# A change to a kernel

A Trainium2 kernel in raw Bass. Each change is traced through the code before it is run; then its result is given, and at the end why.

## The inputs

From the reference program:

~~~python
kernel_name = 'mk_macaron_d2_jaxref_r8_be6ae6'
~~~

The reference program's inputs, by name, type and shape:

~~~text
L0_attn_x: float32 [16, 512, 128]
L0_attn_WQ: float32 [128, 128]
L0_attn_WK: float32 [128, 128]
L0_attn_WV: float32 [128, 128]
L0_ffn_Wg: float32 [128, 8]
L0_ffn_bg: float32 [8]
L0_ffn_W1: float32 [8, 128, 512]
L0_ffn_b1: float32 [8, 512]
L0_ffn_W2: float32 [8, 512, 128]
L0_ffn_b2: float32 [8, 128]
L1_attn_W_in: float32 [512, 128]
L1_attn_conv_w1: float32 [256, 4]
L1_attn_conv_b1: float32 [256]
L1_attn_conv_w2: float32 [256, 4]
L1_attn_conv_b2: float32 [256]
L1_attn_conv_gates: float32 [2]
L1_attn_W_x: float32 [96, 256]
L1_attn_W_dt: float32 [256, 64]
L1_attn_b_dt: float32 [256]
L1_attn_A_log: float32 [256, 16]
L1_attn_D_param: float32 [256]
L1_attn_W_out: float32 [128, 256]
L1_ffn_gate_w: float32 [128, 8]
L1_ffn_w1: float32 [8, 128, 512]
L1_ffn_b1: float32 [8, 512]
L1_ffn_w2: float32 [8, 512, 128]
L1_ffn_b2: float32 [8, 128]
L1_ffn_gamma: float32 [128]
L1_ffn_beta: float32 [128]
~~~

## The kernel

This version passes the check below. Parts that the changes do not touch are left out, as marked.

~~~python
import concourse.bass as bass
from concourse import mybir
from contextlib import ExitStack
F32 = mybir.dt.float32
BF16 = mybir.dt.bfloat16
I32 = mybir.dt.int32
U32 = mybir.dt.uint32
ALU = mybir.AluOpType
ACT = mybir.ActivationFunctionType
AX = mybir.AxisListType
P = 128
BATCH, SEQ, D = 16, 512, 128
TOKENS = BATCH * SEQ
TILES = TOKENS // P
SEQ_TILES = SEQ // P
EXPERTS, TOPK, HIDDEN = 8, 2, 512
FT = HIDDEN // P
BLOCK = 256
BANK = 512
RING = 4
CAPACITY = -(-12 * TOKENS * TOPK // (10 * EXPERTS))
NBLK = TOKENS * TOPK // BLOCK + EXPERTS
REGION = 2 * TOKENS + BLOCK
DUMP = EXPERTS * REGION
ROW = D + 1 + TOPK
NOWHERE = TOPK * TOKENS
SPREAD = BLOCK // P
SIGN = EXPERTS
BASE = SIGN + TOPK * EXPERTS
MIDDLE = BASE + TOPK * EXPERTS
EIGHT = MIDDLE + EXPERTS
NUMBER = EIGHT + EXPERTS
SMALL = NUMBER + NBLK
PACK = HIDDEN + FT * D + FT
EPS = 1e-5
NEG = -1e30
SCALE = D ** -0.5
INNER, STATES, RANK, TAPS = 256, 16, 64, 4
DT = INNER // P
PAD = 2 * (TAPS - 1)
class Chain:
    def __init__(self, eng, sem):
        self.eng, self.sem, self.n, self.base = eng, sem, 0, None
    def turn(self, i, per, turns):
        self.base, self.start, self.per, self.turns = i * per, self.n, per, turns
    def leave(self):
        assert self.n - self.start == self.per, (self.n - self.start, self.per)
        self.n = self.start + self.per * self.turns
        self.base = None
    def link(self, ins):
        ins.then_inc(self.sem, 1)
        self.n += 1
        at = self.n
        yield
        self.eng.wait_ge(self.sem, at if self.base is None else self.base + at)
    def __call__(self, ins):
        straight(self.link(ins))
def straight(*parts):
    for part in parts:
        for _ in part:
            pass
def then(*parts):
    for part in parts:
        yield from part
def weave(*parts):
# ... lines 66 to 85 left out
class Stage:
    def __init__(self, nc, name):
        self.nc, self.name, self.ctx, self.sems = nc, name, ExitStack(), []
    def sem(self, n):
        self.sems.append(self.nc.alloc_semaphore(f"{self.name}_{n}"))
        return self.sems[-1]
    def sb(self, n, shape, dtype=F32):
        return self.ctx.enter_context(self.nc.sbuf_tensor(f"{self.name}_{n}", shape, dtype))
# ... lines 94 to 107 left out
def sequences(eng, body, chain=None, links=0, steps=BATCH, tail=1):
    turns = (steps - 3 - tail) // 2
    for s in range(3):
        body(s, s % 2, s // 2, s == 0, False)
    with eng.Fori(0, turns) as i:
        if chain is not None:
            chain.turn(i, links, turns)
        body(i * 2 + 3, 1, i + 1, False, False)
        body(i * 2 + 4, 0, i + 2, False, False)
        if chain is not None:
            chain.leave()
    for s in range(steps - tail, steps):
        body(s, s % 2, s // 2, False, s == steps - 1)
class Norm:
    def __init__(self, st, k, name, double=False, tiles=SEQ_TILES, cut=None):
        self.k, self.w, self.cut = k, 2 if double else 1, cut or (lambda s: (s * tiles, tiles))
        self.asked, self.logged, self.rooted, self.begun = (st.sem(f"{name}_{n}") for n in ("asked", "logged", "rooted", "begun"))
        self.stats = st.sb(f"{name}_stats", [P, tiles, 6])
        self.scaled = st.sem(f"{name}_scaled")
        self.mean, self.odd, self.var, self.shift, self.back = (st.sb(f"{name}_{n}", [P, tiles]) for n in ("mean", "odd", "var", "shift", "back"))
        self.shifted, self.root, self.newton, self.rstd = (st.sb(f"{name}_{n}", [P, self.w, tiles]) for n in ("shifted", "root", "newton", "rstd"))
    def dve_stats(self, nc, chain, s):
        chain.eng.sem_inc(self.begun, 1)
# ... lines 131 to 134 left out
        yield from chain.link(last)
        nc.vector.tensor_tensor(m, st[:, :, 1], st[:, :, 4], ALU.add)
        nc.vector.tensor_tensor(v, st[:, :, 2], st[:, :, 5], ALU.add)
        yield from chain.link(nc.vector.tensor_tensor(o, st[:, :, 1], st[:, :, 4], ALU.subtract))
        nc.vector.tensor_scalar(m, m, 0.5, None, ALU.mult)
        yield from chain.link(nc.vector.scalar_tensor_tensor(out=o, in0=o, scalar=0.25, in1=o, op0=ALU.mult, op1=ALU.mult))
        yield from chain.link(nc.vector.scalar_tensor_tensor(out=v, in0=v, scalar=1.0 / D, in1=o, op0=ALU.mult, op1=ALU.add))
# ... lines 142 to 145 left out
    def act_root(self, nc, act, s):
# ... lines 147 to 150 left out
        nc.scalar.activation(self.root[:, :, 0:T], self.root[:, :, 0:T], ACT.Exp, scale=-0.5).then_inc(self.rooted, 1)
    def dve_finish(self, nc, dve, chain, s):
# ... lines 153 to 155 left out
        yield from chain.link(nc.vector.scalar_tensor_tensor(out=newton, in0=root, scalar=-0.5, in1=root, op0=ALU.mult, op1=ALU.mult))
        yield from chain.link(nc.vector.tensor_tensor(newton, newton, shifted, ALU.mult))
        yield from chain.link(nc.vector.scalar_tensor_tensor(out=rstd, in0=newton, scalar=1.5, in1=root, op0=ALU.add, op1=ALU.mult))
# ... lines 159 to 161 left out
    def act_apply(self, nc, act, out, s):
        t0, T = self.cut(s)
        act.wait_ge(self.scaled, s + 1)
        for j in range(T):
            last = nc.scalar.activation(out[:, j, 0:D], rows_of(self.k.X, t0 + j), ACT.Identity, bias=self.shift[:, j:j + 1], scale=self.rstd[:, self.w - 1, j:j + 1])
        return last
class Router:
    def __init__(self, st, k, first, psT, psL, psP, sizes=None):
# ... lines 170 to 174 left out
        self.normed, self.flipped, self.turned, self.scored, self.centred = map(st.sem, ("r_normed", "r_flipped", "r_turned", "r_scored", "r_centred"))
        self.exped, self.chosen, self.placed, self.rowed, self.taken = map(st.sem, ("r_exped", "r_chosen", "r_placed", "r_rowed", "r_taken"))
        self.scattered = [st.sem(f"r_scattered{i}") for i in range(1 if self.whole else 2)]
        self.zeroed, self.tabled, self.counted = st.sem("r_zeroed"), st.sem("r_tabled"), st.sem("r_counted")
        self.xn = st.sb("r_xn", places + [ROW])
        self.xnT = st.sb("r_xnT", [P, T * P])
        self.L, self.prob, self.work = (st.sb(f"r_{n}", [P, T, EXPERTS]) for n in ("L", "prob", "work"))
        self.top, self.inv = st.sb("r_top", [P, T]), st.sb("r_inv", [P, T])
# ... lines 183 to 189 left out
    def cut(self, s):
        return (sum(self.sizes[:s]), self.sizes[s]) if self.whole else (s * self.tiles, self.tiles)
# ... lines 192 to 202 left out
    def dve_0(self, nc, dve, chain, s, b, turn):
        k, n = self.k, self.norm
        t0, T = self.cut(s)
        yield from n.dve_finish(nc, dve, chain, s)
        last = n.dve_scales(nc, s)
        if not self.first:
            yield from chain.link(nc.vector.scalar_tensor_tensor(out=n.back[:, 0:T], in0=n.mean[:, 0:T], scalar=-0.5, in1=n.rstd[:, 0, 0:T], op0=ALU.mult, op1=ALU.mult))
# ... lines 210 to 220 left out
    def act_back(self, nc, act, s):
        n = self.norm
        t0, T = self.cut(s)
        for j in range(T):
            x = rows_of(self.k.X, t0 + j)
            nc.scalar.activation(x, x, ACT.Identity, bias=n.back[:, j:j + 1], scale=n.rstd[:, 0, j:j + 1])
# ... lines 227 to 232 left out
    def pe_1b(self, nc, pe, s, b):
# ... lines 234 to 237 left out
        last.then_inc(self.scored, 1)
    def act_1(self, nc, act, s, b):
        n = self.cut(s)[1] * P
        act.wait_ge(self.flipped, s + 1)
        if self.first:
            nc.scalar.activation(self.xnT[:, 0:n], self.psT(b)[:, 0:n], ACT.Copy).then_inc(self.turned, 1)
        else:
            nc.scalar.activation(self.xnT[:, 0:n], self.psT(b)[:, 0:n], ACT.Identity, scale=self.k.gamma[:, :], bias=self.k.beta[:, :]).then_inc(self.turned, 1)
# ... lines 246 to 249 left out
    def dve_2a(self, nc, dve, chain, s, b):
        T = self.cut(s)[1]
        L, top, src = self.L[:, 0:T, :], self.top[:, 0:T], self.psL(b)[:, 0:T * EXPERTS].rearrange("p (t e) -> p t e", t=T)
        dve.wait_ge(self.scored, s + 1)
        if self.first:
            yield from chain.link(nc.vector.tensor_tensor(L, src, self.k.bg[:, :].rearrange("p (a e) -> p a e", a=1).to_broadcast([P, T, EXPERTS]), ALU.add))
            src = L
        yield from chain.link(nc.vector.tensor_reduce(top, src, AX.X, ALU.max))
        nc.vector.tensor_tensor(L, src, self.wide(top, T), ALU.subtract).then_inc(self.centred, 1)
    def act_2(self, nc, act, s):
        T = self.cut(s)[1]
        act.wait_ge(self.centred, s + 1)
        nc.scalar.activation(self.prob[:, 0:T, :], self.L[:, 0:T, :], ACT.Exp).then_inc(self.exped, 1)
    def dve_2b(self, nc, dve, chain, s, b):
        T = self.cut(s)[1]
        k, prob, work, hot, top, inv = self.k, self.prob[:, 0:T, :], self.work[:, 0:T, :], self.hot[:, 0:T, :], self.top[:, 0:T], self.inv[:, 0:T]
        rank = k.small[:, 0:EXPERTS].rearrange("p (a e) -> p a e", a=1).to_broadcast([P, T, EXPERTS])
        dve.wait_ge(self.exped, s + 1)
        for c in range(TOPK):
            h, pv = hot[:, :, c * EXPERTS:(c + 1) * EXPERTS], self.pv[:, c, 0:T]
            yield from chain.link(nc.vector.tensor_reduce(pv, prob, AX.X, ALU.max))
            yield from chain.link(nc.vector.tensor_tensor(work, prob, self.wide(pv, T), ALU.is_equal))
            yield from chain.link(nc.vector.tensor_tensor(work, work, rank, ALU.mult))
            yield from chain.link(nc.vector.tensor_reduce(top, work, AX.X, ALU.max))
            yield from chain.link(nc.vector.tensor_tensor(h, work, self.wide(top, T), ALU.is_equal))
            if c == 0:
                yield from chain.link(nc.vector.scalar_tensor_tensor(out=prob, in0=h, scalar=-4.0, in1=prob, op0=ALU.mult, op1=ALU.add))
        nc.vector.tensor_tensor(self.hot_bf[:, 0:T, :], hot, self.all4(k.small[:, SIGN:SIGN + TOPK * EXPERTS], T), ALU.mult).then_inc(self.chosen, 1)
        yield from chain.link(nc.vector.tensor_tensor(inv, self.pv[:, 0, 0:T], self.pv[:, 1, 0:T], ALU.add))
        yield from chain.link(nc.vector.reciprocal(inv, inv))
# ... lines 280 to 290 left out
    def dve_2c(self, nc, dve, chain, s, b):
# ... lines 292 to 294 left out
        yield from chain.link(nc.vector.tensor_tensor(pos, psP[:, 0:T * W].rearrange("p (t c) -> p t c", t=T), self.all4(self.run[:, :], T), ALU.add))
        nc.vector.tensor_tensor(self.run[:, :], psP[:, T * W:(T + 1) * W], self.run[:, :], ALU.add).then_inc(self.counted, 1)
        yield from chain.link(nc.vector.tensor_tensor(pos, pos, self.hot[:, 0:T, :], ALU.mult))
        yield from chain.link(nc.vector.tensor_reduce(row, pos.rearrange("p t (c e) -> p t c e", c=TOPK), AX.X, ALU.add))
# ... lines 299 to 301 left out
    def links(self):
        return (3, 2, 11 + 2, 3) if self.first else (3 + 1, 1, 11 + 2, 3)
# ... lines 304 to 308 left out
    def pool_one(self, pool, s, b, i):
        if i == 0:
            pool.wait_ge(self.rowed, s + 1)
            pool.sem_inc(self.taken, 1)
        pool.indirect_dma_start(out=self.k.xslots[:, :], out_offset=bass.IndirectOffsetOnAxis(ap=self.ids(s, b)[:, i:i + 1].bitcast(U32), axis=0),
                                in_=self.rows(s, b)[:, i // 2, :], in_offset=None, bounds_check=self.last_row, oob_is_err=False).then_inc(self.scattered[0 if self.whole else b], 16)
    def dve_tables(self, nc, dve, chain, st):
        k, E = self.k, EXPERTS
        names = "n1 start length nblk end before ones".split()
        n1, start, length, nblk, end, before, ones = (st.sb(f"r_{n}", [P, E]) for n in names)
        count_i = st.sb("r_count_i", [P, E], I32)
        owner, late = (st.sb(f"r_{n}", [P, NBLK, E]) for n in ("owner", "late"))
        of_block, row_f = st.sb("r_of_block", [P, NBLK]), st.sb("r_row_f", [P, NBLK])
        middle = k.small[:, MIDDLE:MIDDLE + E]
        per_block = lambda v: v.rearrange("p (a e) -> p a e", a=1).to_broadcast([P, NBLK, E])
        number = k.small[:, NUMBER:NUMBER + NBLK]
        numbers = number.rearrange("p (n a) -> p n a", a=1).to_broadcast([P, NBLK, E])
        counts = st.sb("r_counts", [P, TOPK * E])
        first_n, second_n = counts[:, 0:E], counts[:, E:2 * E]
        chain(nc.vector.tensor_tensor(counts[:, :], self.run[:, :], k.small[:, BASE:BASE + TOPK * E], ALU.subtract))
        chain(nc.vector.tensor_tensor(counts[:, :], counts[:, :], k.small[:, SIGN:SIGN + TOPK * E], ALU.mult))
# ... lines 330 to 336 left out
        chain(nc.vector.tensor_tensor(start[:, :], middle, n1[:, :], ALU.subtract))
# ... lines 338 to 344 left out
        chain(nc.vector.tensor_tensor(before[:, :], end[:, :], nblk[:, :], ALU.subtract))
# ... lines 346 to 359 left out
        chain(nc.vector.tensor_tensor(k.middle[:, :], of_block[:, :], row_f[:, :], ALU.subtract))
        chain(nc.vector.tensor_tensor(late[:, :, :], owner[:, :, :], per_block(k.small[:, EIGHT:EIGHT + E]), ALU.mult))
# ... lines 362 to 369 left out
    def sp_pads(self, nc, sp, empty, cleared):
        sp.wait_ge(self.tabled, 1)
        sp.wait_ge(cleared, 1)
# ... lines 373 to 375 left out
        for r in at:
            sp.dma_start(self.k.xslots[bass.ds(r, BLOCK), :].rearrange("(p r) d -> p (r d)", p=P), empty).then_inc(self.zeroed, 16)
# ... lines 378 to 380 left out
def clear_rows(nc, rows):
    rows = rows.rearrange("p (r d) -> p r d", d=ROW)
# ... lines 383 to 385 left out
class Take:
    def __init__(self, st, k, source, tiles=SEQ_TILES, cut=None):
        self.k, self.source, self.cut = k, source, cut or (lambda s: (s * tiles, tiles))
        self.arrived = [st.sem(f"t_arrived{i}") for i in range(2)]
        self.taken, self.summed = st.sem("t_taken"), st.sem("t_summed")
# ... lines 391 to 397 left out
    def pe(self, nc, pe, s, b, turn, out):
# ... lines 399 to 405 left out
        last.then_inc(self.summed, 1)
    def dve_sum(self, nc, dve, s, total):
        t0, T = self.cut(s)
        x = self.k.X[:, bass.ds(t0, T), :]
        dve.wait_ge(self.summed, s + 1)
        nc.vector.tensor_tensor(x, x, total[:, 0:T * D].rearrange("p (a d) -> p a d", a=T), ALU.add).then_inc(self.taken, 1)
        dve.wait_ge(self.taken, s + 1)
    def dve(self, nc, dve, chain, s, b, turn):
# ... lines 414 to 416 left out
        for c in range(TOPK):
            yield from chain.link(nc.vector.tensor_tensor(x, x, self.store[:, b, 0:T, c * D:(c + 1) * D], ALU.add))
        dve.sem_inc(self.taken, 1)
STEPS = [SEQ_TILES, SEQ_TILES] + [2 * SEQ_TILES] * (TILES // SEQ_TILES // 2 - 1)
def route_stage(nc, k, name, source, first, x=None, here=(), blank=(), w=None):
    with Stage(nc, name) as st:
        st.sems.extend(here)
        psT, psL, psP = st.pb("psT", [P, 2 * SEQ_TILES * P]), st.pb("psL", [P, 2, BANK]), st.pb("psP", [P, BANK])
        R = Router(st, k, first, lambda b: psT[:, :], lambda b: psL[:, b % 2, :], lambda b: psP[:, :], STEPS)
        G = Take(st, k, source, max(STEPS), R.cut) if source is not None else None
        psG = st.pb("psG", [P, 2 * SEQ_TILES * D]) if G else None
        empty = st.sb("empty", [P, SPREAD * ROW])
        blanked, linked, cleared, loaded, gated, exped = map(st.sem, ("blanked", "linked", "cleared", "loaded", "gated", "exped"))
# ... lines 430 to 436 left out
        def _(dve):
# ... lines 438 to 440 left out
            clear_rows(nc, empty[:, :]).then_inc(cleared, 1)
# ... lines 442 to 459 left out
            if w:
# ... lines 461 to 467 left out
                nc.vector.tensor_scalar(k.gates[:, :], k.gates[:, :], gmax[:, :], None, ALU.subtract).then_inc(gated, 1)
                dve.wait_ge(exped, 2)
# ... lines 470 to 476 left out
        def _(act):
# ... lines 478 to 487 left out
            if w:
                act.wait_ge(loaded, 7 * 16)
                nc.scalar.activation(k.A[:, :, :], k.col[:, :, 4:], ACT.Exp).then_inc(exped, 1)
                act.wait_ge(gated, 1)
                nc.scalar.activation(k.gates[:, :], k.gates[:, :], ACT.Exp).then_inc(exped, 1)
# ... lines 493 to 513 left out
        def _(sp):
# ... lines 515 to 521 left out
            if blank:
                sp.wait_ge(cleared, 1)
# ... lines 524 to 529 left out
            R.sp_pads(nc, sp, empty[:, :], cleared)
            if blank:
                sp.wait_ge(blanked, 16 * len(blank))
def end_stage(nc, k, source, out):
    with Stage(nc, "end") as st:
        G = Take(st, k, source)
        linked, added, saved = st.sem("linked"), st.sem("added"), st.sem("saved")
        block = st.block()
        @block.vector
        def _(dve):
            chain = Chain(dve, linked)
            def one(s, b, turn, first, last):
                straight(G.dve(nc, dve, chain, s, b, turn))
                dve.sem_inc(added, 1)
            sequences(dve, one, chain, 2 * TOPK)
# ... lines 545 to 549 left out
        def _(act):
            for s in range(BATCH):
                act.wait_ge(added, s + 1)
                act.dma_start(out[s * SEQ:(s + 1) * SEQ, :].rearrange("(t p) d -> p t d", p=P), k.X[:, s * 4:s * 4 + 4, :]).then_inc(saved, 16)
            act.wait_ge(saved, BATCH * 16)
def load_rows(eng, k, x, here, s):
    t0, T = sum(STEPS[:s]), STEPS[s]
    eng.dma_start(k.X[:, t0:t0 + T, :], x[t0 * P:(t0 + T) * P, :].rearrange("(t p) d -> p t d", p=P)).then_inc(here[s], 16)
def load_stage(nc, k, x, here, consts, l0_bg, gate_w, gamma, beta):
    with Stage(nc, "load") as st:
        loaded, zeroed, cleared = map(st.sem, ("loaded", "zeroed", "cleared"))
        empty = st.sb("empty", [P, SPREAD * ROW])
        token_i, slot_i = st.sb("token_i", [P, TILES], I32), st.sb("slot_i", [P, SPREAD], I32)
        raw = st.sb("raw", [P, 3 * P])
        counted = st.sem("counted")
        block = st.block()
        @block.gpsimd
        def _(pool):
            nc.gpsimd.iota(token_i[:, :], pattern=[[TOPK * P, TILES]], base=0, channel_multiplier=TOPK)
            nc.gpsimd.iota(slot_i[:, :], pattern=[[1, SPREAD]], base=0, channel_multiplier=SPREAD).then_inc(counted, 1)
        @block.sync
        def _(sp):
            wide = lambda v: v.rearrange("(a e) -> a e", a=1)
            for dst, src in ((raw[:, :], consts[:, P:4 * P]), (k.ident[:, :], consts[:, 0:P]), (k.small[:, :], consts[:, 36 * P:]),
# ... lines 574 to 580 left out
        def _(act):
            act.wait_ge(cleared, 1)
            act.dma_start(k.xslots[DUMP:DUMP + BLOCK, :].rearrange("(p r) d -> p (r d)", p=P), empty[:, :]).then_inc(zeroed, 16)
            act.wait_ge(zeroed, 16)
        @block.vector
        def _(dve):
            nc.vector.memset(k.ones[:, :], 1.0)
            clear_rows(nc, empty[:, :]).then_inc(cleared, 1)
# ... lines 589 to 595 left out
def blocks_stage(nc, k, name, pack, down_bias, gelu, target, affine=False):
    with Stage(nc, name) as st:
        sem, sb, pb = st.sem, st.sb, st.pb
        w_ready = [sem(f"w_ready{i}") for i in range(RING)]
        x_ready = [sem(f"x_ready{i}") for i in range(RING)]
        stored = [sem(f"stored{i}") for i in range(RING)]
        x_flipped, xT_ready, h_summed, h_ready, y_summed, y_biased, y_ready, weighed, g_ready, sent = map(
            sem, ("x_flipped", "xT_ready", "h_summed", "h_ready", "y_summed", "y_biased", "y_ready", "weighed", "g_ready", "sent"))
        W = sb("W", [P, RING, PACK])
        b2 = sb("b2", [P, RING, 1, D])
        xs = sb("xs", [P, RING, SPREAD, ROW])
        to_row = sb("to_row", [P, RING, SPREAD], I32)
        first_g, gate = sb("first_g", [P, 2, SPREAD]), sb("gate", [P, 2, SPREAD])
        xT = sb("xT", [P, 2, BLOCK])
        H = sb("H", [P, 2, FT, BLOCK])
        yr = sb("yr", [P, RING, SPREAD, D])
# ... lines 612 to 644 left out
        def _(pool):
            last_row = pool.to_reg(NOWHERE - 1)
            def one(j, q, t):
                pool.wait_ge(y_ready, j + 1)
                pool.sem_inc(sent, 1)
                for s in range(SPREAD):
# ... lines 651 to 653 left out
            for q in range(RING):
                pool.wait_ge(stored[q], TURNS * SPREAD * 16)
        @block.tensor
        def _(pe):
            def flip_in(j, q, t):
                pe.wait_ge(x_ready[q], t * 16 + 16)
                for s in range(SPREAD):
                    last = nc.tensor.transpose(psX[:, s * P:(s + 1) * P], xs[:, q, s, 0:D], k.ident[:, :])
                last.then_inc(x_flipped, 1)
            def one(j, q, t):
# ... lines 664 to 672 left out
                for f in range(FT):
                    pe.wait_ge(h_ready, j * FT + f + 1)
                    for s in range(SPREAD):
                        last = nc.tensor.matmul(psY[:, b, s * D:(s + 1) * D], H[:, b, f, s * P:(s + 1) * P], W[:, q, HIDDEN + f * D:HIDDEN + (f + 1) * D],
                                                start=(f == 0 and s == 0), stop=(f == FT - 1 and s == SPREAD - 1))
# ... lines 678 to 681 left out
        def _(act):
            with act.Fori(0, TURNS) as t:
                for q in range(RING):
                    b = q % 2
                    for f in range(FT):
                        act.wait_ge(h_summed, (t * RING + q) * FT + f + 1)
                        nc.scalar.activation(H[:, b, f, :], psH[:, f, 0:BLOCK], gelu, bias=W[:, q, HIDDEN + FT * D + f:HIDDEN + FT * D + f + 1]).then_inc(h_ready, 1)
        @block.vector
        def _(dve):
# ... lines 691 to 697 left out
            def meant(j, q, t):
                if not (isinstance(t, int) and t == 0):
                    dve.wait_ge(stored[q], t * SPREAD * 16)
                b, middle = q % 2, k.middle[:, bass.ds(j, 1)]
                nc.vector.scalar_tensor_tensor(out=to_row[:, q, :], in0=k.slot[:, :], scalar=middle, in1=xs[:, q, :, D], op0=ALU.is_ge, op1=ALU.add)
                nc.vector.scalar_tensor_tensor(out=first_g[:, b, :], in0=k.slot[:, :], scalar=middle, in1=xs[:, q, :, D + 1], op0=ALU.is_lt, op1=ALU.mult)
                nc.vector.scalar_tensor_tensor(out=gate[:, b, :], in0=k.slot[:, :], scalar=middle, in1=xs[:, q, :, D + 2], op0=ALU.is_ge, op1=ALU.mult).then_inc(weighed, 1)
                dve.wait_ge(weighed, j + 1)
                nc.vector.tensor_tensor(gate[:, b, :], gate[:, b, :], first_g[:, b, :], ALU.add).then_inc(g_ready, 1)
            def one(j, q, t):
                b = q % 2
                if not final(j):
                    turn_in(j + 1, (q + 1) % RING)
                dve.wait_ge(y_summed, j + 1)
                nc.vector.tensor_tensor(yr[:, q, :, :], psY[:, b, 0:SPREAD * D].rearrange("p (s d) -> p s d", s=SPREAD), b2[:, q, :, :].to_broadcast([P, SPREAD, D]), ALU.add).then_inc(y_biased, 1)
                dve.wait_ge(y_biased, j + 1)
                dve.wait_ge(g_ready, j + 1)
                nc.vector.tensor_tensor(yr[:, q, :, :], yr[:, q, :, :], gate[:, b, :].rearrange("p (s a) -> p s a", a=1).to_broadcast([P, SPREAD, D]), ALU.mult).then_inc(y_ready, 1)
                if not final(j):
                    meant(j + 1, (q + 1) % RING, t + (q + 1) // RING)
            turn_in(0, 0)
            meant(0, 0, 0)
            turns(dve, one)
def attention_stage(nc, k, wqkv, source):
    with Stage(nc, "att") as st:
# ... lines 723 to 730 stand in the diff
        QT, KT = sb("QT", [P, 2, SEQ]), sb("KT", [P, 2, SEQ])
# ... lines 732 to 738 stand in the diff
        psR = pb("psR", [P, SEQ])
        G = Take(st, k, source)
        N = Norm(st, k, "n")
        R = Router(st, k, True, lambda b: psT[:, :], lambda b: psR[:, 0:4 * EXPERTS], lambda b: psR[:, 256:])
        block = st.block()
        ST = SEQ_TILES
        @block.sync
        def _(sp):
            sp.dma_start(W[:, :, :], wqkv).then_inc(w_ready, 16)
            for s in range(BATCH):
                G.load(sp, s)
            R.sp_pads(nc, sp, empty[:, :], cleared)
        there = lambda s, d: not isinstance(s, int) or 0 <= s + d < BATCH
        positive = lambda count: not isinstance(count, int) or count > 0
        @block.gpsimd
        def _(pool):
            R.pool_start(pool)
            def body(s, b, turn, first, last):
                if there(s, -2):
                    R.pool(pool, s - 2, b)
            sequences(pool, body, tail=3)
            R.pool(pool, BATCH - 2, 0)
            R.pool(pool, BATCH - 1, 1)
        @block.tensor
        def _(pe):
            pe.wait_ge(w_ready, 16)
            def project_a(s):
                pe.wait_ge(normed, s + 1)
                if positive(s):
                    pe.wait_ge(qk_ready, s * 2)
                for j in range(ST):
                    ins = nc.tensor.transpose(psT[:, j * P:(j + 1) * P], xn[:, j, :], k.ident[:, :])
                ins.then_inc(flipped, 1)
            def project_qk(s):
                pe.wait_ge(turned, s + 1)
                if positive(s):
                    pe.wait_ge(v_ready, s)
                nc.tensor.matmul(psQ[:, :], W[:, 0, :], xnT[:, :], start=True, stop=True).then_inc(q_summed, 1)
                nc.tensor.matmul(psT[:, :], W[:, 1, :], xnT[:, :], start=True, stop=True).then_inc(k_summed, 1)
            def project_v(s):
                pe.wait_ge(qk_ready, s * 2 + 1)
                for j in range(ST):
                    ins = nc.tensor.matmul(psQ[:, j * P:(j + 1) * P], xnT[:, j * P:(j + 1) * P], W[:, 2, :], start=True, stop=True)
                ins.then_inc(v_summed, 1)
            def scores(s, b, i):
                t, h, n = s * ST + i, i % 2, (i + 1) * P
                if i == 0:
                    pe.wait_ge(qk_ready, s * 2 + 2)
                if positive(t - 1):
                    pe.wait_ge(topped, t - 1)
                if i > 0:
                    nc.tensor.matmul(psS[:, h, 0:i * P], QT[:, b, i * P:n], KT[:, b, 0:i * P], start=True, stop=True)
                nc.tensor.matmul(psS[:, h, i * P:n], QT[:, b, i * P:n], KT[:, b, i * P:n], start=True, stop=False)
                nc.tensor.matmul(psS[:, h, i * P:n], k.ident_bf[:, :], k.causal[:, :], start=False, stop=True).then_inc(scored, 1)
            def flip_p(s, i):
                pe.wait_ge(exped, s * ST + i + 1)
                for j in range(i + 1):
                    ins = nc.tensor.transpose(psE[:, i % 2, j * P:(j + 1) * P], E[:, i % 2, j * P:(j + 1) * P], k.ident[:, :])
                ins.then_inc(p_flipped, 1)
            def weigh(s, b, i):
                t = s * ST + i
                pe.wait_ge(p_turned, t + 1)
                if i == 0:
                    pe.wait_ge(v_ready, s + 1)
                if positive(t):
                    pe.wait_ge(added, t)
                for j in range(i + 1):
                    ins = nc.tensor.matmul(psO[:, :], PT[:, i % 2, j * P:(j + 1) * P], V[:, b, j, :], start=(j == 0), stop=(j == i))
                ins.then_inc(summed, 1)
            def body(s, b, turn, first, last):
                for i in range(ST):
                    if i + 1 < ST:
                        scores(s, b, i + 1)
                    elif there(s, 1):
# ... lines 813 to 815 left out
                    elif there(s, -1):
                        flip_p(s - 1, ST - 1)
                    if i >= 2:
                        weigh(s, b, i - 2)
                    elif there(s, -1):
                        weigh(s - 1, 1 - b, i + 2)
                    if i == 0 and there(s, -2):
                        if there(s, 1):
                            pe.wait_ge(turned, s + 2)
                        R.pe_1a(nc, pe, s - 2, b)
                    if i == 1:
                        if there(s, -2):
                            if positive(s - 2):
                                pe.wait_ge(R.rowed, s - 2)
                            R.pe_1b(nc, pe, s - 2, b)
                        if there(s, 1):
                            project_qk(s + 1)
                    if i == 2 and there(s, 1):
                        project_v(s + 1)
                    if i == 3:
                        if there(s, -2):
                            R.pe_2(nc, pe, s - 2, b)
                        if there(s, 2):
                            project_a(s + 2)
            project_a(0)
            project_qk(0)
            project_v(0)
            scores(0, 0, 0)
            project_a(1)
            sequences(pe, body, tail=3)
            s, b = BATCH - 1, 1
            flip_p(s, 3)
            R.pe_1a(nc, pe, s - 1, 0)
            pe.wait_ge(R.rowed, s - 1)
            R.pe_1b(nc, pe, s - 1, 0)
            weigh(s, b, 2)
            weigh(s, b, 3)
            R.pe_2(nc, pe, s - 1, 0)
            R.pe_1a(nc, pe, s, b)
            pe.wait_ge(R.rowed, s)
            R.pe_1b(nc, pe, s, b)
            R.pe_2(nc, pe, s, b)
        @block.scalar
        def _(act):
            act.preload_act_table_set("natural_log_exp_and_others")
            def normal(s):
                N.act_apply(nc, act, xn, s).then_inc(normed, 1)
            def turn_rows(s):
                act.wait_ge(flipped, s + 1)
                nc.scalar.activation(xnT[:, :], psT[:, :], ACT.Copy).then_inc(turned, 1)
            def project_qk(s, b):
                act.wait_ge(q_summed, s + 1)
                nc.scalar.activation(QT[:, b, :], psQ[:, :], ACT.Copy).then_inc(qk_ready, 1)
                act.wait_ge(k_summed, s + 1)
                nc.scalar.activation(KT[:, b, :], psT[:, :], ACT.Copy).then_inc(qk_ready, 1)
# ... lines 871 to 876 stand in the diff
                if positive(t - 1):
                    act.wait_ge(summed, t - 1)
                nc.scalar.activation(PT[:, i % 2, 0:n], psE[:, i % 2, 0:n], ACT.Copy).then_inc(p_turned, 1)
            def body(s, b, turn, first, last):
                for i in range(ST):
# ... lines 882 to 887 stand in the diff
                    nc.scalar.activation(E[:, i % 2, 0:n], S[:, i % 2, 0:n], ACT.Exp, bias=ntop[:, i:i + 1], scale=SCALE,
                                         accum_out=total[:, i:i + 1]).then_inc(exped, 1)
                    if i > 0:
                        turn_p(s, i - 1)
                    elif there(s, -1):
                        turn_p(s - 1, ST - 1)
                    if i == 0:
                        if there(s, -2):
                            R.act_1(nc, act, s - 2, b)
                        if there(s, 2):
                            N.act_root(nc, act, s + 2)
                    if i == 1:
                        if there(s, 1):
                            project_qk(s + 1, 1 - b)
                        if there(s, -1):
                            R.norm.act_root(nc, act, s - 1)
                    if i == 2:
                        if there(s, 1):
                            project_v(s + 1, 1 - b)
                        if there(s, 2):
                            normal(s + 2)
                    if i == 3:
                        if there(s, 2):
                            turn_rows(s + 2)
                        if there(s, -1):
                            R.act_0(nc, act, s - 1, 1 - b, turn - 1 + b)
            N.act_root(nc, act, 0)
            normal(0)
            turn_rows(0)
            project_qk(0, 0)
            project_v(0, 0)
# ... lines 919 to 924 stand in the diff
            R.act_1(nc, act, s - 1, 0)
            R.act_2(nc, act, s - 1)
            R.norm.act_root(nc, act, s)
            R.act_0(nc, act, s, b, s // 2)
            R.act_1(nc, act, s, b)
            R.act_2(nc, act, s)
# ... lines 931 to 936 stand in the diff
                yield from G.dve(nc, dve, chain, s, b, turn)
                yield from N.dve_stats(nc, chain, s)
            def normalize(s):
                yield from N.dve_finish(nc, dve, chain, s)
# ... lines 941 to 953 stand in the diff
                dve.wait_ge(exped, t + 1)
                yield from chain.link(nc.vector.reciprocal(inv[:, i:i + 1], total[:, i:i + 1]))
                dve.wait_ge(summed, t + 1)
                nc.vector.scalar_tensor_tensor(out=rows_of(k.X, t), in0=psO[:, :], scalar=inv[:, i:i + 1], in1=rows_of(k.X, t),
                                               op0=ALU.mult, op1=ALU.add).then_inc(added, 1)
            def renormalize(s):
                dve.wait_ge(added, (s + 1) * ST)
                yield from R.norm.dve_stats(nc, chain, s)
            straight(stats(0, 0, 0), normalize(0), stats(1, 1, 0), normalize(1))
            def body(s, b, turn, first, last):
                before, ahead, older = there(s, -1), there(s, 2), there(s, -2)
                weave(then(mask(s, 0), finish(s - 1, 2) if before else ()), stats(s + 2, b, turn + 1) if ahead else iter(()))
                straight(mask(s, 1))
                if before:
                    straight(finish(s - 1, 3), renormalize(s - 1))
                if older:
                    straight(R.dve_2a(nc, dve, chain, s - 2, b))
# ... lines 971 to 977 stand in the diff
            weave(R.dve_2c(nc, dve, chain, s - 1, 0), R.dve_0(nc, dve, chain, s, b, s // 2))
            straight(R.dve_2a(nc, dve, chain, s, b), R.dve_2b(nc, dve, chain, s, b), R.dve_2c(nc, dve, chain, s, b))
            R.dve_tables(nc, dve, chain, st)
def scan_stage(nc, k, source):
    with Stage(nc, "ssm") as st:
        sem, sb, pb = st.sem, st.sb, st.pb
        Win, Wtap, Wx, Wdt, Wout, col, A, diag, mixer = k.Win, k.Wtap, k.Wx, k.Wdt, k.Wout, k.col, k.A, k.diag, k.mixer
        xn = sb("xn", [P, 4, D])
        hT = sb("hT", [P, PAD + SEQ])
        pre = sb("pre", [P, 2 * DT, SEQ])
        absv, soft = pre[:, 0:DT, :], pre[:, DT:, :]
        zs, xc, delta = (sb(n, [P, 2, DT, SEQ]) for n in ("zs", "xc", "delta"))
        low = sb("low", [RANK + 2 * STATES, SEQ])
        v, rest = sb("v", [P, DT, SEQ]), sb("rest", [P, DT, SEQ])
        RA, RH, RP = 4, 4, 4
        dA, H, HC = (sb(n, [P, r, DT, SEQ]) for n, r in (("dA", RA), ("H", RH), ("HC", RP)))
        ST, NB = SEQ_TILES, STATES
        SKIP = 10
        CHUNK, SLOTS = 2, 4
        CHUNKS = STATES // CHUNK
        BC = sb("BC", [P, SLOTS, 2, CHUNK, SEQ])
        empty = dA[:, 0, :, :].rearrange("p a t -> p (a t)")[:, 0:SPREAD * ROW]
        psA, psX, ux = pb("psA", [P, SEQ]), pb("psX", [P, DT, SEQ]), pb("ux", [P, DT, SEQ])
        psR, psY = pb("psR", [P, SEQ]), pb("psY", [P, DT, SEQ])
        bc_ready, rows_out = [sem(f"bc_ready{i}") for i in range(SLOTS)], sem("rows_out")
        G, N = Take(st, k, source), Norm(st, k, "n")
        R = Router(st, k, False, lambda b: psR[:, :], lambda b: psR[:, 0:4 * EXPERTS], lambda b: psR[:, 256:])
        linked, setup, normed, flipped, turned, fronted, emptied, z_fronted, z_done, silu_done, mixes, mixed = map(
            sem, "linked setup normed flipped turned fronted emptied z_fronted z_done silu_done mixes mixed".split())
        projected, low_ready, one_ready, dt_summed, v_half, v_ready, abs_ready, u_ready, l_ready, rest_ready, sized, delta_ready, ux_ready = map(
            sem, "projected low_ready one_ready dt_summed v_half v_ready abs_ready u_ready l_ready rest_ready sized delta_ready ux_ready".split())
        dA_ready, dBx_half, dBx_done, h_half, h_ready, hc_ready, y_summed, y_ready, out_summed, added, cleared = map(
            sem, "dA_ready dBx_half dBx_done h_half h_ready hc_ready y_summed y_ready out_summed added cleared".split())
        block = st.block()
        LAST = BATCH - 1
        there = lambda s: 0 <= s < BATCH
# ... lines 1014 to 1018 left out
        def _(sp):
# ... lines 1020 to 1034 left out
            R.sp_pads(nc, sp, empty, cleared)
        @block.tensor
        def _(pe):
# ... lines 1038 to 1043 left out
            def flip(s):
                pe.wait_ge(normed, s + 1)
                at_least(pe, v_ready, s)
                for j in range(ST):
# ... lines 1048 to 1067 left out
            def mix(s):
                pe.wait_ge(silu_done, s + 1)
                pe.wait_ge(z_done, s * DT + DT)
                for dt, out in enumerate((psA, psR)):
                    if dt == 1:
                        pe.wait_ge(G.taken, min(s + 2, BATCH))
                        at_least(pe, added, s - 1)
# ... lines 1075 to 1088 left out
            def out(s):
                pe.wait_ge(y_ready, s + 1)
                pe.wait_ge(G.taken, min(s + 4, BATCH))
                for j in range(ST):
# ... lines 1093 to 1105 left out
            def logits(s):
                pe.wait_ge(added, s + 1)
# ... lines 1108 to 1110 left out
            def places(s):
                pe.wait_ge(added, min(s + 2, LAST))
# ... lines 1113 to 1128 left out
            for s in range(BATCH):
                b = s % 2
                before, after, later, older = there(s - 1), there(s + 1), there(s + 2), there(s - 2)
# ... lines 1132 to 1176 left out
        def _(act):
            def to_hT(s):
                act.wait_ge(flipped, s + 1)
                nc.scalar.activation(hT[:, PAD:], psA[:, :], ACT.Copy).then_inc(turned, 1)
            def empty(s, g, front):
                act.wait_ge(fronted, s * 4 + g + 1)
                at_least(act, sized, s)
                nc.scalar.activation(pre[:, g, :], front, ACT.Identity, bias=col[:, g % DT, g // DT:g // DT + 1]).then_inc(emptied, 1)
# ... lines 1185 to 1194 left out
            def to_xc(s, b):
                for dt, front in enumerate((psA, psR)):
                    act.wait_ge(mixes, s * DT + dt + 1)
                    nc.scalar.activation(xc[:, b, dt, :], front[:, :], ACT.Copy).then_inc(mixed, 1)
            def to_low(s):
                act.wait_ge(projected, s + 1)
                at_least(act, rows_out, s * 16)
                nc.scalar.activation(low[:, :], psA[0:RANK + 2 * STATES, :], ACT.Copy).then_inc(low_ready, 1)
            def soften(s):
                for dt in range(DT):
                    act.wait_ge(dt_summed, s * DT + dt + 1)
                    nc.scalar.activation(absv[:, dt, :], psA[:, :], ACT.Abs, bias=col[:, dt, 2:3]).then_inc(abs_ready, 1)
                    nc.scalar.activation(v[:, dt, :], psA[:, :], ACT.Relu, bias=col[:, dt, 2:3]).then_inc(v_half if dt == 0 else v_ready, 1)
                act.wait_ge(abs_ready, s * DT + DT)
                nc.scalar.activation(soft, absv, ACT.Exp, scale=-1.0).then_inc(u_ready, 1)
                act.wait_ge(u_ready, s + 1)
                nc.scalar.activation(rest[:, :, :], soft, ACT.Identity, bias=1.0).then_inc(one_ready, 1)
            def lengthen(s):
                act.preload_act_table_set("natural_log")
                act.wait_ge(u_ready, s + 1)
                nc.scalar.activation(absv, soft, ACT.Ln, bias=1.0).then_inc(l_ready, 1)
                act.preload_act_table_set("natural_log_exp_and_others")
            def decay(s, b, n):
# ... lines 1218 to 1220 left out
                for dt in range(DT):
                    last = nc.scalar.activation(dA[:, n % RA, dt, 1:], delta[:, b, dt, 1:], ACT.Exp, scale=A[:, dt, n:n + 1])
# ... lines 1223 to 1230 left out
            for g in range(4):
                empty(0, g, fronts[0][g])
# ... lines 1233 to 1240 left out
            empty(1, 0, psA[:, :])
            decay(0, 0, 0)
            empty(1, 1, psR[:, :])
            decay(0, 0, 1)
            decay(0, 0, 2)
            for s in range(BATCH):
                b = s % 2
                before, after, later, older = there(s - 1), there(s + 1), there(s + 2), there(s - 2)
                for n in range(NB):
                    if n + 3 < NB:
                        decay(s, b, n + 3)
                    elif after:
# ... lines 1253 to 1255 left out
                    if n == 2 and after:
                        empty(s + 1, 2, psA[:, :])
                    if n == 4 and later:
                        N.act_root(nc, act, s + 2)
                    if n == 4 and after:
                        empty(s + 1, 3, psA[:, :])
# ... lines 1262 to 1281 left out
                    if n == 12 and later:
                        to_hT(s + 2)
                        empty(s + 2, 0, psA[:, :])
                    if n == 13 and later:
                        empty(s + 2, 1, psR[:, :])
# ... lines 1287 to 1292 left out
        def _(pool):
            R.pool_start(pool)
            for s in range(BATCH):
                for n in range(NB):
# ... lines 1297 to 1301 left out
                    if n >= 8 and there(s - 2):
# ... lines 1303 to 1306 left out
        def _(dve):
# ... lines 1308 to 1311 left out
            def normalize(s):
                yield from N.dve_finish(nc, dve, chain, s)
                N.dve_scales(nc, s).then_inc(N.scaled, 1)
            def correct(s):
                dve.wait_ge(one_ready, s + 1)
                nc.vector.scalar_tensor_tensor(out=rest[:, :, :], in0=rest[:, :, :], scalar=-1.0, in1=soft, op0=ALU.add, op1=ALU.subtract, reverse1=True).then_inc(rest_ready, 1)
# ... lines 1318 to 1332 left out
            def add(s):
                dve.wait_ge(out_summed, s + 1)
                four = k.X[:, bass.ds(s * ST, ST), :]
                nc.vector.tensor_tensor(four, four, psR[:, :].rearrange("p (a d) -> p a d", a=ST), ALU.add).then_inc(added, 1)
                dve.wait_ge(added, s + 1)
# ... lines 1338 to 1368 left out
            for s in range(BATCH):
                b = s % 2
                before, after, later, older = there(s - 1), there(s + 1), there(s + 2), there(s - 2)
# ... lines 1372 to 1401 left out
            clear_rows(nc, empty).then_inc(cleared, 1)
# ... lines 1403 to 1408 left out
def macaron_kernel(nc, x, consts, l0_pack, l1_pack, l0_b2, l1_b2, wqkv, l0_bg, l0_wg, l1_wg, gamma, beta, w_in, taps, w_x, w_dt, w_out, col, conv_gates, out):
    k = Core()
    with ExitStack() as ctx:
        sb = lambda n, s, t=F32: ctx.enter_context(nc.sbuf_tensor(n, s, t))
# ... lines 1413 to 1415 left out
        k.before = sb("before", [P, P], BF16)
# ... lines 1417 to 1422 left out
        k.token, k.slot = sb("token", [P, TILES]), sb("slot", [P, SPREAD])
# ... lines 1424 to 1430 left out
        k.col, k.gates, k.A = sb("col", [P, DT, 4 + STATES]), sb("gates", [P, 2]), sb("A", [P, DT, STATES])
        k.bc_rows = nc.dram_tensor("bc_rows", [2, 2 * STATES, SEQ], F32, kind="Internal").ap()
        k.xslots = nc.dram_tensor("xslots", [DUMP + BLOCK, ROW], F32, kind="Internal").ap()
        back = {n: nc.dram_tensor(f"{n}_back", [NOWHERE, D], F32, kind="Internal").ap() for n in "abcd"}
        here = [nc.alloc_semaphore(f"x_here{i}") for i in range(len(STEPS))]
        load_stage(nc, k, x, here, consts, l0_bg, (l0_wg, l1_wg), gamma, beta)
        route_stage(nc, k, "to_a", None, True, x, here, (back["a"], back["b"]),
                    {"in": w_in, "taps": taps, "x": w_x, "dt": w_dt, "out": w_out, "col": col, "gates": conv_gates})
        blocks_stage(nc, k, "a", l0_pack, l0_b2, ACT.Gelu_apprx_tanh, back["a"])
        attention_stage(nc, k, wqkv, back["a"])
        blocks_stage(nc, k, "b", l0_pack, l0_b2, ACT.Gelu_apprx_tanh, back["b"])
        route_stage(nc, k, "to_c", back["b"], False)
        blocks_stage(nc, k, "c", l1_pack, l1_b2, ACT.Gelu, back["c"], affine=True)
        scan_stage(nc, k, back["c"])
        blocks_stage(nc, k, "d", l1_pack, l1_b2, ACT.Gelu, back["d"], affine=True)
        end_stage(nc, k, back["d"], out)
def kernel(**inputs):
    import numpy as np
    import concourse.bacc as bacc
    from concourse.bass_utils import run_bass_kernel_spmd as run
    a = {n: np.asarray(v) for n, v in inputs.items()}
    def pack(w1, b1, w2):
        return np.concatenate([w1, w2.reshape(EXPERTS, FT, P, D).transpose(0, 2, 1, 3).reshape(EXPERTS, P, FT * D),
                               b1.reshape(EXPERTS, FT, P).transpose(0, 2, 1)], axis=2)
    r, c = np.arange(P)[:, None], np.arange(P)[None, :]
    consts = np.zeros((P, 36 * P + SMALL), np.float32)
    consts[:, 0:P] = r == c
    consts[:, P:2 * P] = r < c
    consts[:, 2 * P:3 * P] = np.where(c > r, NEG, 0.0)
    consts[:, 3 * P:4 * P] = r == c
    for n in range(32):
        consts[:96, (4 + n) * P:(5 + n) * P] = (np.arange(96) % 32 == n)[:, None]
    e = np.arange(EXPERTS)
    middle = e * REGION + TOKENS
    consts[:, 36 * P:] = np.concatenate([EXPERTS - e, np.repeat([-1, 1], EXPERTS), middle - 1, middle, middle, e, np.arange(NBLK)])
    two = lambda v: v.reshape(DT, P, -1).transpose(1, 0, 2)
    rows = lambda n: a[f"L1_attn_{n}"].reshape(INNER, -1)
    arrays = {
        "x": a["L0_attn_x"].reshape(TOKENS, D),
        "consts": consts,
        "l0_pack": pack(a["L0_ffn_W1"], a["L0_ffn_b1"], a["L0_ffn_W2"]),
        "l1_pack": pack(a["L1_ffn_w1"], a["L1_ffn_b1"], a["L1_ffn_w2"]),
        "l0_b2": a["L0_ffn_b2"], "l1_b2": a["L1_ffn_b2"],
        "wqkv": np.stack([a["L0_attn_WQ"].T, a["L0_attn_WK"].T, a["L0_attn_WV"].T], axis=1),
        "l0_bg": a["L0_ffn_bg"], "l0_wg": a["L0_ffn_Wg"], "l1_wg": a["L1_ffn_gate_w"],
        "gamma": a["L1_ffn_gamma"], "beta": a["L1_ffn_beta"],
        "w_in": a["L1_attn_W_in"].T,
        "taps": np.stack([a["L1_attn_conv_w1"].T, a["L1_attn_conv_w2"].T])[None],
        "w_x": two(a["L1_attn_W_x"].T), "w_dt": a["L1_attn_W_dt"].T, "w_out": two(a["L1_attn_W_out"].T),
        "col": two(np.concatenate([rows("conv_b1"), rows("conv_b2"), rows("b_dt"), rows("D_param"), rows("A_log")], axis=1)),
        "conv_gates": a["L1_attn_conv_gates"],
    }
    nc = bacc.Bacc("TRN2", target_bir_lowering=False, num_devices=1)
    given, args = {}, []
    for name, v in arrays.items():
        v = np.ascontiguousarray(v)
# ... lines 1487 to 1491 left out
~~~

## The check

Each version is built for the chip and then run in the instruction-level simulator with its race detector on. The run must end, and the outputs must be finite and agree with the reference within bounds. A version can fail by a data race, a semaphore race, a deadlock, NaN or inf, wrong values, a read of memory that it has not written, or a refusal by the build. The simulator fills memory that was never written with NaN and refuses most reads of bytes that still belong to an earlier tile.

## Change 1, to the kernel above

~~~diff
--- before.py
+++ after.py
@@ -723,8 +723,8 @@
         sem, sb, pb = st.sem, st.sb, st.pb
         w_ready, linked, normed, flipped, turned, q_summed, k_summed, v_summed, qk_ready, v_ready = map(
             sem, ("w_ready", "linked", "normed", "flipped", "turned", "q_summed", "k_summed", "v_summed", "qk_ready", "v_ready"))
-        scored, topped, exped, p_flipped, p_turned, summed, added, holed, cleared = map(
-            sem, ("scored", "topped", "exped", "p_flipped", "p_turned", "summed", "added", "holed", "cleared"))
+        scored, topped, exped, distant, p_flipped, p_turned, summed, added, holed, cleared, large = map(
+            sem, ("scored", "topped", "exped", "distant", "p_flipped", "p_turned", "summed", "added", "holed", "cleared", "large"))
         W = sb("W", [P, 3, P])
         xn = sb("xn", [P, 4, D])
         xnT = sb("xnT", [P, SEQ])
@@ -732,7 +732,7 @@
         V = sb("V", [P, 2, 4, D])
         hole, S, E, PT = (sb(n, [P, 2, SEQ]) for n in ("hole", "S", "E", "PT"))
         top, ntop, total, inv = (sb(n, [P, SEQ_TILES]) for n in ("top", "ntop", "total", "inv"))
-        empty = sb("empty", [P, SPREAD * ROW])
+        empty, big = sb("empty", [P, SPREAD * ROW]), sb("big", [P, 1])
         psT = pb("psT", [P, SEQ])
         psQ, psO = pb("psQ", [P, SEQ]), pb("psO", [P, D])
         psS, psE = pb("psS", [P, 2, SEQ]), pb("psE", [P, 2, SEQ])
@@ -871,6 +871,12 @@
             def project_v(s, b):
                 act.wait_ge(v_summed, s + 1)
                 nc.scalar.activation(V[:, b, :, :], psQ[:, :].rearrange("p (a d) -> p a d", a=4), ACT.Copy).then_inc(v_ready, 1)
+            def holes(s, i):
+                t, n, h = s * ST + i, (i + 1) * P, i % 2
+                act.wait_ge(scored, t + 1)
+                nc.scalar.activation(hole[:, h, 0:n], psS[:, h, 0:n], ACT.Abs, scale=1e36).then_inc(distant, 1)
+                act.wait_ge(distant, t + 1)
+                nc.scalar.activation(hole[:, h, 0:n], hole[:, h, 0:n], ACT.Relu, scale=NEG, bias=big[:, :]).then_inc(holed, 1)
             def turn_p(s, i):
                 t, n = s * ST + i, (i + 1) * P
                 act.wait_ge(p_flipped, t + 1)
@@ -882,6 +888,12 @@
                     t, n = s * ST + i, (i + 1) * P
                     if i == 2 and there(s, -2):
                         R.act_2(nc, act, s - 2)
+                    if positive(t):
+                        act.wait_ge(topped, t)
+                    if i + 1 < ST:
+                        holes(s, i + 1)
+                    elif there(s, 1):
+                        holes(s + 1, 0)
                     act.wait_ge(topped, t + 1)
                     if positive(t - 1):
                         act.wait_ge(p_flipped, t - 1)
@@ -919,6 +931,8 @@
             N.act_root(nc, act, 1)
             normal(1)
             turn_rows(1)
+            act.wait_ge(large, 1)
+            holes(0, 0)
             sequences(act, body, tail=3)
             s, b = BATCH - 1, 1
             turn_p(s, 3)
@@ -931,6 +945,7 @@
         @block.vector
         def _(dve):
             chain = Chain(dve, linked)
+            nc.vector.memset(big[:, :], -NEG).then_inc(large, 1)
             clear_rows(nc, empty[:, :]).then_inc(cleared, 1)
             chain(R.dve_start(nc))
             def stats(s, b, turn):
@@ -941,13 +956,11 @@
                 N.dve_scales(nc, s).then_inc(N.scaled, 1)
             def mask(s, i):
                 t, n, h = s * ST + i, (i + 1) * P, i % 2
-                dve.wait_ge(scored, t + 1)
-                yield from chain.link(nc.vector.tensor_scalar(hole[:, h, 0:n], psS[:, h, 0:n], 0.0, NEG, ALU.is_equal, ALU.mult))
+                dve.wait_ge(holed, t + 1)
                 if positive(t - 1):
                     dve.wait_ge(exped, t - 1)
-                dve.sem_inc(holed, 1)
-                chain(nc.vector.tensor_tensor_reduce(out=S[:, h, 0:n], in0=psS[:, h, 0:n], in1=hole[:, h, 0:n], scale=1.0, scalar=3.0 * NEG,
-                                                     op0=ALU.add, op1=ALU.max, accum_out=top[:, i:i + 1]))
+                yield from chain.link(nc.vector.tensor_tensor_reduce(out=S[:, h, 0:n], in0=psS[:, h, 0:n], in1=hole[:, h, 0:n], scale=1.0, scalar=3.0 * NEG,
+                                                     op0=ALU.subtract, op1=ALU.max, accum_out=top[:, i:i + 1]))
                 nc.vector.tensor_scalar(ntop[:, i:i + 1], top[:, i:i + 1], -SCALE, None, ALU.mult).then_inc(topped, 1)
             def finish(s, i):
                 t = s * ST + i
@@ -971,7 +984,7 @@
                 weave(then(mask(s, 2), finish(s, 0)), normalize(s + 2) if ahead else iter(()), R.dve_2b(nc, dve, chain, s - 2, b) if older else iter(()))
                 weave(then(mask(s, 3), finish(s, 1), R.dve_2c(nc, dve, chain, s - 2, b) if older else ()),
                       R.dve_0(nc, dve, chain, s - 1, 1 - b, turn - 1 + b) if before else iter(()))
-            sequences(dve, body, chain, 2 * (3 * ST + 2 + 4 + 3 + 4 + sum(R.links())), tail=3)
+            sequences(dve, body, chain, 2 * (2 * ST + 2 + 4 + 3 + 4 + sum(R.links())), tail=3)
             s, b = BATCH - 1, 1
             straight(finish(s, 2), R.dve_2a(nc, dve, chain, s - 1, 0), finish(s, 3))
             weave(R.dve_2b(nc, dve, chain, s - 1, 0), renormalize(s))
~~~

### Trace

1. The diff, hunk by hunk:
   - Semaphores: adds `distant` and `large`; `holed` keeps its name.
   - SBUF: adds `big` [P, 1] fp32, 4 bytes a partition.
   - ACT `holes(s, i)`: reads `psS[:, h, 0:n]`, writes `hole[:, h, 0:n]` by Abs at scale 1e36, waits on `distant`, rewrites `hole` by Relu with scale NEG and bias `big`, increments `holed`.
   - ACT body: waits `topped >= t`, then calls `holes` for the next tile.
   - ACT prologue: `act.wait_ge(large, 1)`, `holes(0, 0)`.
   - DVE prologue: `memset(big, -NEG)`.
   - DVE `mask`: drops the `scored` wait, the is_equal instruction and `sem_inc(holed)`; waits on `holed`; the reduce subtracts instead of adding.
   - Links per sequence: `3 * ST` becomes `2 * ST`.

2. New names and operands. `big` is written by the memset that carries `large`, and ACT waits `large >= 1` before the first Relu, so its first read is ordered. `-NEG` is 1e30 and 1e36 is below the fp32 limit of about 3.4e38, so both constants are representable. ScalarE may read PSUM, and the output is SBUF fp32. The Trainium skill's ScalarE page says abs and relu are filler in every table set, so the preloaded set serves. The 4-byte growth needs no sum.

3. Link count. The old `mask` made two links (the is_equal and the `chain(...)` reduce) and `finish` one reciprocal, three a tile. Now the reduce is one link and the reciprocal one, two a tile. `2 * ST` agrees with `leave`'s assertion.

4. Does `holes` overwrite `hole` while DVE still reads it? Tile t+1 uses slot (t+1)%2, last read by `mask` of t-1. ACT first waits `topped >= t`. The t-th increment rides on the `ntop` instruction of tile t-1, issued after that tile's reduce passed its link wait. For t = 0 the slot is fresh. At a symbolic t, `positive` is true and the wait is emitted. The slot is free each time.

5. Does PE overwrite `psS` under ACT or DVE? `scores` of tile t+2 writes the bank of tile t after `pe.wait_ge(topped, t + 1)`. `topped` t+1 follows DVE's reduce of t, which followed `holed` t+1, which followed the Abs read. ACT reads t+1 in one bank while DVE reads t in the other: each half of [P, 2, SEQ] fp32 is 512 × 4 = 2048 bytes, one bank. In a shared bank, DVE comes after ACT through `holed`. The removed `scored` wait is replaced transitively, since `holes` waits `scored >= t + 1`.

6. The remaining moved waits. `S[:, h]` is still protected by `dve.wait_ge(exped, t - 1)` before the reduce. The second `hole` write follows `act.wait_ge(distant, t + 1)`, so the same-engine dependence is ordered. `distant` and `holed` each rise once a tile from one engine, and `distant` is waited on before its next increment, so no other increment can meet those waits.

7. Deadlock, first trip. PE prints `project_qk(0)`, `project_v(0)`, `scores(0, 0, 0)`, then `project_a(1)`. ACT has run `normal(1)` and `turn_rows(1)` before `holes(0, 0)`, so `scored` 1 arrives. At i = 0 `holes(0, 1)` needs `scored` 2; PE's body opens with `scores(s, b, 1)`, whose `topped` wait is skipped at t = 1.

8. Deadlock, a middle trip. At ACT i = 2, `R.act_2` precedes `holes(s, 3)`, which needs `scored` 4s+4. PE issues `scores(s, 3)` at the top of i = 2 after `topped` 4s+2, given by `mask(s, 1)`. PE's earlier i = 1 work waits on `turned` s+2, on `p_turned` from ACT's i = 0, and on `added` from DVE's `finish(s - 1, 2)`, all before this point. DVE's `mask(s, 3)` waits for `holes(s, 3)`, which does not depend on it.

9. Deadlock, sequence ends. At i = 3, `holes(s + 1, 0)` needs the next sequence's first scores; those PE lines (813 to 815) are left out. The `qk_ready` increments for s+1 come from ACT's i = 1, already past. At s = 15 `there(s, 1)` is false, so 64 calls match 64 masks. The printed lines show no cycle.

10. Values of an ordinary score. Take psS = 5: Abs gives 5e36, finite. Relu's argument is 5e36 × -1e30 + 1e30, which overflows to -inf, and Relu gives 0. For psS = 0 the result is 1e30, and subtracting it equals the old addition of NEG. The final `hole` agrees with the old one in magnitude for both cases.

11. Values of a causally masked score. The diagonal block gets `nc.tensor.matmul(psS[:, h, i * P:n], k.ident_bf[:, :], k.causal[:, :], start=False, stop=True)`, and the host builds `np.where(c > r, NEG, 0.0)`. Every entry above the diagonal is therefore about -1e30 in `psS`. The skill's ScalarE page gives x' = fma(x, scale, bias) in fp32: -1e30 × 1e36 = -1e66, which is -inf. Abs of that is +inf, and `nc.scalar.activation(hole[:, h, 0:n], psS[:, h, 0:n], ACT.Abs, scale=1e36)` writes +inf into SBUF `hole`.

12. Is that inf removed before it matters? The Relu argument is -1e30 × inf + 1e30 = -inf, and Relu makes 0, so S becomes -1e30 and no NaN follows by arithmetic. The final output would stay finite. But the intermediate tile holds inf after the first instruction of `holes(0, 0)`: row 0 alone has 127 such entries. No line clamps the product, and the old code formed no value beyond about 3e30.

13. Weighing. Orders, banks, link counts and values after Relu appear sound. The one certain event is inf stored on the way, on every schedule, at tile 0 of the attention stage. If only final outputs were examined, the version would pass. With infinities on the way counted, the Abs at scale 1e36 applied to the -1e30 mask is expected to fail first.

Verdict before the run: it produces NaN or inf (chance of passing: 32 in 100).

### Result

The version produced NaN or inf.

~~~text
NonfiniteError: dt.float32@att_psS_set:[[1024, 128], [1, 128]]_scaled_and_biased has 8128 nonfinite elements, 49.609375%
~~~

## Trying a fix

Steps 11 and 13 found this fault: Abs of `psS` at scale 1e36 on the -1e30 mask. The 8128 elements are the 128 × 127 / 2 above the diagonal, 49.609375% of 128 × 128. Step 10's Relu product, -1e30 × 5e36, overflows likewise and must also be bounded.

~~~diff
--- before.py
+++ after.py
@@ -875,7 +875,9 @@
                 t, n, h = s * ST + i, (i + 1) * P, i % 2
                 act.wait_ge(scored, t + 1)
-                nc.scalar.activation(hole[:, h, 0:n], psS[:, h, 0:n], ACT.Abs, scale=1e36).then_inc(distant, 1)
-                act.wait_ge(distant, t + 1)
-                nc.scalar.activation(hole[:, h, 0:n], hole[:, h, 0:n], ACT.Relu, scale=NEG, bias=big[:, :]).then_inc(holed, 1)
+                nc.scalar.activation(hole[:, h, 0:n], psS[:, h, 0:n], ACT.Abs, scale=1e8).then_inc(distant, 1)
+                act.wait_ge(distant, t * 2 + 1)
+                nc.scalar.activation(hole[:, h, 0:n], hole[:, h, 0:n], ACT.Relu, scale=-1.0, bias=big[:, :]).then_inc(distant, 1)
+                act.wait_ge(distant, t * 2 + 2)
+                nc.scalar.activation(hole[:, h, 0:n], hole[:, h, 0:n], ACT.Relu, scale=1e38).then_inc(holed, 1)
             def turn_p(s, i):
                 t, n = s * ST + i, (i + 1) * P
@@ -946,5 +948,5 @@
         def _(dve):
             chain = Chain(dve, linked)
-            nc.vector.memset(big[:, :], -NEG).then_inc(large, 1)
+            nc.vector.memset(big[:, :], 1e-8).then_inc(large, 1)
             clear_rows(nc, empty[:, :]).then_inc(cleared, 1)
             chain(R.dve_start(nc))
~~~

The mask now reaches about 1e38 in Abs, and Relu sees about -1e38, both finite. A zero score gives 1e-8, which the last Relu raises to 1e30; a score of at least 1e-16 in magnitude gives 0. `distant` now rises twice a tile, and both waits follow that count. The vector links are unchanged. The remaining risks are a nonzero score below 1e-16 and a deadlock or race in the left-out lines that the first fault hid. Chance of passing: 85 in 100.

The patched version passed the check.

The run bears out the patch as a whole: the reported overflow is gone, and no second fault appeared. The old Relu's overflow was never reached by a run, so that half of the cause rests on arithmetic, and the two edits were not tested apart. The patch cures the fault and was not run on a chip. It costs one more ACT instruction and wait a tile. A nonzero score clearly below 1e-16 in magnitude keeps a `hole` value so large that it drops out of the softmax with the zeros, whereas the comparison before the change masked only exact zeros.

## Why change 1 failed

The rule that decides the case is finiteness of the scaled and biased input, which the check tests inside the activation, before the function is applied. Before the change no activation formed the mask: DVE compared with `ALU.is_equal` and multiplied the 0 or 1 result by `NEG`, so no product passed 1e30 in magnitude.

Plain arithmetic would end finite, since Relu(-inf) is 0, but the special results of Abs and Relu for -inf are not printed here, so harm to a chip is not settled.

The trace in hindsight. The forecast of NaN or inf was right, and step 11 decided it. Step 12's 127 entries in row 0 extend to the reported count. Step 13 is false in "The one certain event is inf stored on the way": step 10's own arithmetic makes the Relu argument -inf for ordinary scores too, a second overflow, and the message names the scaled and biased input, not a stored result. Step 10's "Relu gives 0", step 11's "writes +inf into SBUF" and step 12's continuation rest on special results of Abs and Relu that no line shown gives. The result settles step 13's doubt whether intermediate infinities count. Step 6 goes too far in "no other increment can meet those waits": `holes` for tile t + 1 needs only `topped` t, so its `holed` increment can arrive before DVE has waited for `holed` t + 1. That is harmless, because the same engine orders it after the increments that the wait counts. Step 9 leaned on left-out PE lines; the patched version keeps that order of calls and ended without a deadlock.

To carry over. When a change gives a ScalarE activation a huge scale, multiply it by the largest magnitude its input holds, mask constants included, and check that scale × input + bias stays within fp32 even if a later step would discard the infinity.
